# A change to a kernel

A Trainium2 kernel in raw Bass. Each change is traced through the code before it is run; then its result is given, and at the end why.

## The inputs

From the reference program:

~~~python
kernel_name = 'mk_flamingo_gated_d1_seqx_r8_4a3276'
~~~

The reference program's inputs, by name, type and shape:

~~~text
x: float32 [8, 128, 256]
ctx_2048: float32 [8, 128, 256]
g_xattn: float32 [1]
g_ffn: float32 [1]
L0_xattn_wq: float32 [256, 256]
L0_xattn_bq: float32 [256]
L0_xattn_wkv: float32 [512, 256]
L0_xattn_bkv: float32 [512]
L0_xattn_wp: float32 [256, 256]
L0_xattn_bp: float32 [256]
L0_ffn_gate_weight: float32 [64, 256]
L0_ffn_Wg: float32 [64, 176, 256]
L0_ffn_Wu: float32 [64, 176, 256]
L0_ffn_Wd: float32 [64, 256, 176]
L0_ffn_Sg: float32 [352, 256]
L0_ffn_Su: float32 [352, 256]
L0_ffn_Sd: float32 [256, 352]
~~~

## The kernel

This version passes the check below. Parts that the changes do not touch are left out, as marked.

~~~python
import concourse.bass as bass
from concourse import mybir
from contextlib import ExitStack
import numpy as np
P = 128
TILES, TOK, D = 8, 128, 256
T = TILES * TOK
HALF = T // 2
KC = D // P
HEADS, DH = 16, 16
VW = 32
ROWG = 4
HPC = HEADS // KC
EXPERTS, GROUPS, TOPG, TOPK = 64, 8, 3, 6
GSIZE = EXPERTS // GROUPS
CAP = 96
M = 176
MR = M - P
WG = 2 * M
ODD_AT = 64
MAINW = KC * WG + D
MS = 352
# ... lines 23 to 37 stand in the diff
UNIT_BANK = (0, 1, 2, 3, 0, 1, 5, 4)
XQ_BANK = (6, 7, 6, 7)
ST_BANK = 2
Y_BANK = (7,) * (TILES - 2) + (5, 5)
RING = 8
PAIRS = RING // 2
GBUF = 8
OBUF = 8
BEHIND = 4
# ... lines 47 to 49 left out
ROUND = 12582912.0
LOWEST = -87.33
MARK, CHOSEN = 1.0, 2.0
SCALE = 1.0 / float(np.sqrt(DH))
def gated_block(nc, a, out):
# ... lines 55 to 57 left out
    with ctx:
        def sb(name, shape, dt=f32):
            return ctx.enter_context(nc.sbuf_tensor(name, shape, dt))
        def sem(name):
            return ctx.enter_context(nc.semaphore(name))
# ... lines 63 to 65 left out
        parts = dram("parts", (PARTS, D))
        def carver(arena):
            at = [0]
            def cut(n, parts=P):
                at[0] += n
                return arena[0:parts, at[0] - n:at[0]]
            return cut
        stream = sb("stream", [P, 20 * T])
        cut = carver(stream)
        cut(20 * T - 10 * T)
        kEO = cut(KC * TILES * 2 * TOK).rearrange("p (c b j t) -> p c b j t", c=KC, b=TILES, j=2)
        qT = cut(KC * T).rearrange("p (c t) -> p c t", c=KC)
        probs = [cut(HEADS * TOK) for _ in range(2)]
        cut = carver(stream)
        wmain, wrem = [], []
        for _ in range(2):
            wmain += [cut(MAINW) for _ in range(RING)]
            wrem += [cut(D, ODD_AT + MR) for _ in range(PAIRS)]
# ... lines 84 to 91 stand in the diff
        xqT = cut(KC * T).rearrange("p (k t) -> p k t", k=KC)
        w_rows, w_fix = [cut(4 * D).rearrange("p (c h) -> p c h", c=4) for _ in range(2)]
        wkv = cut(KC * 2 * D).rearrange("p (k h) -> p k h", k=KC)
        vpad = cut(TILES * HEADS * VW).rearrange("p (b h e) -> p b h e", b=TILES, h=HEADS)
        headsT = [cut(4 * TOK) for _ in range(2)]
        cut = carver(scratch)
        sact = cut(3 * T)
        sgate = [cut(512) for _ in range(2)]
        key, key2 = [cut(HALF) for _ in range(2)]
        lists = cut(2 * EXPERTS, CAP)
        first, lastm = cut(CAP, CAP), cut(CAP)
        slots = cut(EXPERTS, CAP)
        logit, pexp = [cut(TILES * EXPERTS).rearrange("p (b e) -> p b e", b=TILES) for _ in range(2)]
        eout = cut(TILES * (EXPERTS + 8 - TOPK)).rearrange("p (b e) -> p b e", b=TILES)
        sup = [cut(512) for _ in range(2)]
        gx = [cut(D, CAP) for _ in range(GBUF)]
        rankS = cut(TILES * EXPERTS).rearrange("p (b e) -> p b e", b=TILES)
        third_silu = cut(M, CAP)
        x = sb("x", [P, TILES, D])
        xn = sb("xn", [P, TILES, D])
        xq = sb("xq", [P, TILES, D])
        one_rank = xq[:, 0:2].rearrange("p b h -> p (b h)").rearrange("p (b e) -> p b e", b=TILES)
        ctxT = sb("ctxT", [P, KC, T])
        hT = ctxT
        cut = carver(ctxT[:].rearrange("p k t -> p (k t)"))
# ... lines 117 to 130 left out
        ident = sb("ident", [P, P])
        identb = sb("identb", [P, P], bf16)
        before = sb("before", [P, P])
        beforeb = sb("beforeb", [P, P], bf16)
        lowerb = sb("lowerb", [P, P], bf16)
        onesb = sb("onesb", [P, P], bf16)
        onesf = sb("onesf", [P, P])
        slotc = sb("slotc", [P, 2 + 2 * EXPERTS + 2])
        rowbase, spare = slotc[:, 2:2 + EXPERTS], slotc[:, 2 + EXPERTS:2 + 2 * EXPERTS]
        parity = slotc[:, 2 + 2 * EXPERTS:]
        tokv = xn[:, 0:4].rearrange("p b h -> p (b h)").rearrange("p (i t) -> p i t", i=2)
        zeros = sb("zeros", [P, 2 * D])
# ... lines 143 to 157 left out
        wdiag = sb("wdiag", [P, 2, P])
        wscale = sb("wscale", [P, D])
        oq = sb("oq", [P, TILES, D], bf16)
        oT = [sb(f"oT{i}", [P, KC, P], bf16) for i in range(2)]
        rows = sb("rows", [P, TILES, D])
        cut = carver(rows[:].rearrange("p b h -> p (b h)"))
        gxT = [cut(KC * CAP).rearrange("p (k t) -> p k t", k=KC) for _ in range(2)]
# ... lines 165 to 171 stand in the diff
        rtotal = sb("rtotal", [P, TILES])
        gbest = sb("gbest", [P, TILES, GROUPS + 8 - TOPG])
        gtop = sb("gtop", [P, TILES, 8])
        g8 = sb("g8", [P, TILES, 8])
        e8 = sb("e8", [P, TILES, 8])
        gout = sb("gout", [P, TILES, GROUPS + 8 - TOPG])
        gcap = sb("gcap", [P, TILES, GROUPS])
        cand = sb("cand", [P, TILES, EXPERTS + 8 - TOPK])
        etop = sb("etop", [P, TILES, 8])
        sel = sb("sel", [P, TILES, EXPERTS], bf16)
        selS = sb("selS", [P, HALF], bf16)
        last = sb("last", [P, 4])
        order = sb("order", [2 * EXPERTS, CAP])
        reverse = sb("reverse", [CAP, CAP])
        empty = sb("empty", [CAP, EXPERTS])
        gidx = sb("gidx", [CAP, EXPERTS], u32)
        sidx = sb("sidx", [CAP, EXPERTS], u32)
        sgu = sb("sgu", [P, KC, 2, MS])
        sdn = sb("sdn", [P, 3, D])
        wrank = sb("wrank", [P, TOPK, TILES])
        psum = ctx.enter_context(nc.psum_tensor("psum", [P, 8, 512], f32))
        bank = [psum[:, i] for i in range(8)]
        got_x, got_x2, got_w, got_w2, got_ctx, got_ctx2, got_kv, got_v, got_bias, got_small, got_const, got_gate, got_tokv, got_shared, got_reverse = [
            sem(n) for n in ("got_x", "got_x2", "got_w", "got_w2", "got_ctx", "got_ctx2", "got_kv", "got_v", "got_bias", "got_small", "got_const", "got_gate",
                             "got_tokv", "got_shared", "got_reverse")]
        got_main = [sem(f"got_main{r}") for r in range(2 * RING)]
        got_rows = [sem(f"got_rows{i}") for i in range(GBUF)]
        table_out = sem("table_out")
# ... lines 200 to 206 stand in the diff
        consts_b = sem("consts_b")
        mv_done, bn_done, bn2_done, veps_done, rstd_done, nmr_done, xn_done = [
            sem(n) for n in ("mv_done", "bn_done", "bn2_done", "veps_done", "rstd_done", "nmr_done", "xn_done")]
        xq_done, xqT_psum, xqT_done = sem("xq_done"), sem("xqT_psum"), sem("xqT_done")
        wq_scale, wq_done, w_done, w_psum, wT_done = [sem(n) for n in ("wq_scale", "wq_done", "w_done", "w_psum", "wT_done")]
        unit_psum, unit_done, odd_done, kbias_done = [sem(n) for n in ("unit_psum", "unit_done", "odd_done", "kbias_done")]
        v_psum, v_done = sem("v_psum"), sem("v_done")
        vpad_zero, headsT_done, heads_psum = sem("vpad_zero"), sem("headsT_done"), sem("heads_psum")
        s_psum, max_done, split_done, nm_psum, nm_done, st_psum, exp_done, pv_psum, norm_done, oq_done, att_chain, ors_done, round_done = [
            sem(n) for n in ("s_psum", "max_done", "split_done", "nm_psum", "nm_done", "st_psum", "exp_done",
                             "pv_psum", "norm_done", "oq_done", "att_chain", "ors_done", "round_done")]
        oT_psum, oT_done, y_psum, y1_done, x2_done = [
            sem(n) for n in ("oT_psum", "oT_done", "y_psum", "y1_done", "x2_done")]
        h_done, hT_psum, hT_done, logit_psum, shift_done, pexp_done = [
            sem(n) for n in ("h_done", "hT_psum", "hT_done", "logit_psum", "shift_done", "pexp_done")]
        weight_done, sel_done, selT_psum, key_done, pos_psum, over_done, overT_psum, overT_done = [
            sem(n) for n in ("weight_done", "sel_done", "selT_psum", "key_done", "pos_psum", "over_done",
                             "overT_psum", "overT_done")]
        selS_done, rank_psum, rankS_done, key_made, last_done = [
            sem(n) for n in ("selS_done", "rank_psum", "rankS_done", "key_made", "last_done")]
        slotc_done, lists_done, lists_psum = sem("slotc_done"), sem("lists_done"), sem("lists_psum")
        order_done, slot_psum, idx_done = sem("order_done"), sem("slot_psum"), sem("idx_done")
# ... lines 229 to 238 stand in the diff
        def rem_slot(j):
            return j % (2 * PAIRS)
        units = [("k", 0, 0), ("k", 1, 0), ("k", 0, 1), ("k", 1, 1), ("q", 0, 0), ("q", 1, 0), ("q", 0, 1), ("q", 1, 1)]
        token_rows = lambda t, n: t.rearrange("(a p) h -> p a h", p=P)[:, n]
        block = ctx.enter_context(nc.Block())
        @block.sync
        def _(sp):
            sp.dma_start(x[:, 0:4], a["x"][:, 0:4]).then_inc(got_x, 16)
            sp.dma_start(wkv[:, :, 0:D], a["wkv"][:, :, 0:D]).then_inc(got_kv, 16)
            sp.dma_start(ctxT[:, :, 0:512], a["ctxT"][:, :, 0:512]).then_inc(got_ctx, 16)
            sp.dma_start(x[:, 4:8], a["x"][:, 4:8]).then_inc(got_x2, 16)
            sp.dma_start(w_rows[:, 0:2], a["w_rows"][:, 0:2]).then_inc(got_w, 16)
            sp.dma_start(ctxT[:, :, 512:T], a["ctxT"][:, :, 512:T]).then_inc(got_ctx2, 16)
            sp.dma_start(wkv[:, :, D:2 * D], a["wkv"][:, :, D:2 * D]).then_inc(got_v, 16)
            sp.dma_start(w_rows[:, 2:4], a["w_rows"][:, 2:4]).then_inc(got_w2, 16)
            sp.dma_start(gateT[:], a["gateT"]).then_inc(got_gate, 16)
            sp.dma_start(reverse[:], a["reverse"]).then_inc(got_reverse, 16)
            sp.wait_ge(pool_set, 1)
            sp.dma_start(table[T:ROWS].rearrange("(p a) h -> p (a h)", p=P), zeros[:]).then_inc(table_out, 16)
            sp.dma_start(sgu[:], a["sgu"]).then_inc(got_shared, 16)
            sp.dma_start(sdn[:, 0:2], a["sdn"][0:2 * P].rearrange("(c p) h -> p c h", p=P)).then_inc(got_shared, 16)
            sp.dma_start(sdn[0:SCH[2][1], 2], a["sdn"][2 * P:MS]).then_inc(got_shared, 16)
            def load(e, r):
                sp.dma_start(wmain[r], a["wmain"][e]).then_inc(got_main[r], 16)
            def load_rem(j, r):
                sp.dma_start(wrem[r], a["wrem"][j]).then_inc(got_main[2 * r + 1], 16)
# ... lines 265 to 268 left out
            sp.dma_start(parts[0:TOPK * T].rearrange("(p a b) h -> p a (b h)", p=P, b=2),
                         zeros[:, 0:2 * D].unsqueeze(1).broadcast_to([P, TOPK * T // P // 2, 2 * D])).then_inc(parts_zero, 16)
            sp.wait_ge(oq_done, TILES)
            sp.dma_start(tokv, a["tokv"]).then_inc(got_tokv, 16)
            sp.wait_ge(pv_psum, TILES)
# ... lines 274 to 277 left out
            for b in range(0, TILES, 2):
                sp.wait_ge(h_done, b + 2)
                for n in (b, b + 1):
                    sp.dma_start(table[P * n:P * n + P], rows[:, n]).then_inc(table_out, 16)
            with sp.Fori(0, LAPS) as lap:
                for r in range(2 * RING):
                    if r % 2 == 0:
                        sp.wait_ge(down_psum, lap * (2 * PAIRS) + (r // 2 + 1))
                        sp.nop(nofuse=True)
                    e = bass.ds(lap * (2 * RING) + (2 * RING + r), 1)
                    load_from = a["wmain"][e].squeeze(0)
                    sp.dma_start(wmain[r], load_from).then_inc(got_main[r], 16)
# ... lines 290 to 302 stand in the diff
        def _(pool):
            g = nc.gpsimd
            g.memset(zeros[:], 0.0).then_inc(pool_set, 1)
            g.memset(vpad, 0.0).then_inc(vpad_zero, 1)
            pool.wait_ge(vpad_zero, 1)
            g.memset(vpad[:, :, :, DH:DH + 1], 1.0).then_inc(vpad_zero, 1)
            g.memset(neghalf[:], -0.5).then_inc(pool_set, 1)
            g.memset(onesb[:], 1.0).then_inc(pool_set, 1)
# ... lines 311 to 318 left out
            for i in range(2):
                n = slice(4 * i, 4 * i + 4)
# ... lines 321 to 323 left out
            for i in range(2):
                g.tensor_scalar(w_fix[:, i], w_rows[:, i], wrs[:, i:i + 1], ROUND, ALU.mult, ALU.add).then_inc(wq_done, 1)
            for i in range(2):
                pool.wait_ge(wq_done, 1 + i)
                g.tensor_scalar(w_rows[:, i], w_fix[:, i], ROUND, wsc[:, i:i + 1], ALU.subtract, ALU.mult).then_inc(wq_done, 1)
            pool.wait_ge(got_const, 32)
            g.tensor_copy(identb[:], ident[:]).then_inc(consts_b, 1)
            g.tensor_copy(beforeb[:], before[:]).then_inc(consts_b, 1)
# ... lines 332 to 335 left out
            for b in range(TILES):
                pool.wait_ge(xn_done, b + 1)
                g.tensor_tensor(x[:, b], x[:, b], bvp[:, 1], ALU.add).then_inc(xp_done, 1)
            def residual(m):
                pool.wait_ge(y1_done, m + 1)
                g.tensor_tensor(x[:, m], xq[:, m], x[:, m], ALU.add).then_inc(x2_done, 1)
            def heads_to_int(b):
                pool.wait_ge(ors_done, b + 1)
                g.tensor_scalar(xn[:, b], xq[:, b], ors[:, b:b + 1], ROUND, ALU.mult, ALU.add).then_inc(round_done, 1)
                pool.wait_ge(round_done, b + 1)
                g.tensor_scalar(oq[:, b], xn[:, b], ROUND, None, ALU.subtract).then_inc(oq_done, 1)
# ... lines 347 to 362 left out
            def shared_hidden(u):
                h, c = u // 3, u % 3
                n = SCH[c][1]
                pool.wait_ge(sgate_done, u + 1)
                pool.wait_ge(sup_done, u + 1)
                g.tensor_tensor(sact[0:n, c * T + 512 * h:c * T + 512 * h + 512], sgate[u % 2][0:n], sup[u % 2][0:n], ALU.mult).then_inc(sact_done, 1)
# ... lines 369 to 371 left out
            g.tensor_tensor(key2, selS[:], tokv[:, 1], ALU.mult).then_inc(key_done, 1)
            g.tensor_tensor(first, ident[0:CAP, 0:CAP], slotc[0:CAP, 0:1].broadcast_to([CAP, CAP]), ALU.mult).then_inc(slotc_done, 1)
# ... lines 374 to 377 left out
            def gather(e):
                g.indirect_dma_start(gx[e % GBUF], None, table, bass.IndirectOffsetOnAxis(gidx[:, e:e + 1], 0)).then_inc(got_rows[e % GBUF], 16)
            def scatter(e):
                pool.wait_ge(orow_done, e + 1)
                g.indirect_dma_start(parts, bass.IndirectOffsetOnAxis(sidx[:, e:e + 1], 0), orow[e % OBUF], None).then_inc(out_done[e % OBUF], 16)
            pool.wait_ge(table_out, 16 * (TILES + 1))
            pool.wait_ge(idx_done, 1)
# ... lines 385 to 405 stand in the diff
            act.dma_start(bqk[:], a["bqk"]).then_inc(got_bias, 16)
            act.dma_start(slotc[:], a["consts"][:, 2 * P:]).then_inc(got_bias, 16)
            for i, t in enumerate((ident, before)):
                act.dma_start(t[:], a["consts"][:, P * i:P * i + P]).then_inc(got_const, 16)
            act.dma_start(gates[:], a["gates"].broadcast_to([P, 2])).then_inc(got_small, 16)
            for i in range(2):
                act.dma_start(bvp[:, i], a["bvp"][i:i + 1].broadcast_to([P, D])).then_inc(got_small, 16)
            def unit_out(u):
# ... lines 414 to 417 left out
                else:
                    for j in range(2):
                        s.activation(kEO[:, c, 4 * half:4 * half + 4, j], bank[UNIT_BANK[u]].rearrange("p (b t) -> p b t", b=4), ACT.Identity,
                                     bias=kbias[:, c, j:j + 1], scale=parity[:, j:j + 1]).then_inc((unit_done, odd_done)[j], 1)
            def normalise(b):
                s.activation(xn[:, b], x[:, b], ACT.Identity, bias=nmr[:, b:b + 1], scale=rstd[:, b:b + 1]).then_inc(xn_done, 1)
            def xq_across(j):
                act.wait_ge(xqT_psum, j + 1)
                s.activation(xqT[:, :, 256 * j:256 * j + 256], bank[XQ_BANK[j]][:].rearrange("p (k t) -> p k t", k=KC), ACT.Copy).then_inc(xqT_done, 1)
# ... lines 427 to 437 left out
            s.activation(wqT[:].rearrange("p k (c o) -> p c k o", c=2), bank[4].rearrange("p (c k o) -> p c k o", c=2, k=KC), ACT.Copy).then_inc(wT_done, 1)
# ... lines 439 to 451 left out
            s.activation(wpT[:].rearrange("p k (c o) -> p c k o", c=2), bank[5][:, 0:256].bitcast(bf16).rearrange("p (c k o) -> p c k o", c=2, k=KC), ACT.Copy).then_inc(wT_done, 1)
            def negmax_across(b):
# ... lines 454 to 456 left out
                s.activation(negmaxT[b % 2][:], bank[7][:, 256:256 + TOK // 2].bitcast(bf16), ACT.Copy).then_inc(nm_done, 1)
            def heads_out(b):
# ... lines 459 to 461 left out
                s.activation(headsT[b % 2], bank[6], ACT.Copy).then_inc(headsT_done, 1)
            def heads_row(m):
                act.wait_ge(oT_psum, m + 1)
                s.activation(oT[m % 2][:], bank[6][:, 0:TOK].bitcast(bf16).rearrange("p (k t) -> p k t", k=KC), ACT.Copy).then_inc(oT_done, 1)
            def second_norm(b):
                s.activation(rows[:, b, 0:D], x[:, b], ACT.Identity, bias=nmr[:, b:b + 1], scale=rstd[:, b:b + 1]).then_inc(h_done, 1)
            def h_across(j):
                act.wait_ge(hT_psum, j + 1)
                s.activation(hT[:, :, 256 * j:256 * j + 256], bank[H_BANK[j]][:].rearrange("p (k t) -> p k t", k=KC), ACT.Copy).then_inc(hT_done, 1)
            def silu_gate(u):
                act.wait_ge(sg_psum, u + 1)
                if u >= 2:
                    act.wait_ge(sact_done, u - 1)
                n = SCH[u % 3][1]
                s.activation(sgate[u % 2][0:n], bank[2 * (u % 2)][0:n], ACT.Silu).then_inc(sgate_done, 1)
                s.activation(sup[u % 2][0:n], bank[2 * (u % 2) + 1][0:n], ACT.Copy, scale=tg[0:n, 1:2]).then_inc(sup_done, 1)
            def exponential(b, i):
# ... lines 479 to 481 left out
                s.activation(probs[b % 2].rearrange("p (c r t) -> p r c t", c=KC, r=ROWG)[:, 2 * i:2 * i + 2],
                             psum[:, ST_BANK + 2 * i:ST_BANK + 2 * i + 2].rearrange("p r (c t) -> p r c t", c=KC),
                             ACT.Exp, scale=SCALE).then_inc(exp_done, 1)
# ... lines 485 to 505 left out
            def exponentials(half):
                act.wait_ge(shift_done, half + 1)
                for b in range(4 * half, 4 * half + 4):
                    s.activation(pexp[:, b], logit[:, b], ACT.Exp, accum_out=total[:, b:b + 1]).then_inc(pexp_done, 1)
# ... lines 510 to 519 left out
            s.activation(selS[:], bank[4][:, 0:HALF // 2].bitcast(bf16), ACT.Copy).then_inc(selS_done, 1)
# ... lines 521 to 523 left out
            s.activation(rankS.rearrange("p (h b) e -> p h b e", h=2), bank[6].rearrange("p (b h e) -> p h b e", h=2, e=EXPERTS), ACT.Copy).then_inc(rankS_done, 1)
# ... lines 525 to 527 left out
            s.activation(lists, bank[7][0:CAP, 0:2 * EXPERTS], ACT.Copy).then_inc(lists_done, 1)
            exponentials(0)
            exponentials(1)
            def silu_of(e):
                act.wait_ge(up_psum, e + 1)
                s.activation(silu[e % (LAG + 1)], bank[UP_BANK[e % (LAG + 1)]][0:CAP, 0:M], ACT.Silu).then_inc(silu_done, 1)
            def rows_out(j):
                act.wait_ge(down_psum, j + 1)
                for e in (2 * j, 2 * j + 1):
                    if e >= OBUF:
                        act.wait_ge(out_done[e % OBUF], 16 * (e // OBUF))
                    s.activation(orow[e % OBUF], bank[4 + e % 2][0:CAP, 0:D], ACT.Copy).then_inc(orow_done, 1)
            for e in range(EXPERTS):
# ... lines 541 to 557 stand in the diff
            chain = [0]
            def link(ins):
                chain[0] += 1
                ins.then_inc(dve_chain, 1)
                dve.wait_ge(dve_chain, chain[0])
            def stats(b, done):
                v.bn_stats(stat[:, b], x[:, b]).then_inc(done, 1)
            def norm_scalars(half):
                n = slice(4 * half, 4 * half + 4)
# ... lines 567 to 569 left out
                link(i)
                v.tensor_scalar(veps[:, n], mv[:, n, 1], EPS, None, ALU.add).then_inc(veps_done, 1)
            def norm_shift(half):
                n = slice(4 * half, 4 * half + 4)
                dve.wait_ge(rstd_done, 1 + half)
                v.scalar_tensor_tensor(out=nmr[:, n], in0=mv[:, n, 0], scalar=-1.0, in1=rstd[:, n], op0=ALU.mult, op1=ALU.mult).then_inc(nmr_done, 1)
            def weight_scales(i):
                link(v.tensor_reduce(wamax[:, i:i + 2], w_rows[:, i:i + 2], AX.X, ALU.max, apply_absolute_value=True))
                v.tensor_scalar(wsc[:, i:i + 2], wamax[:, i:i + 2], 1.0 / 127.0, 1e-8, ALU.mult, ALU.max).then_inc(wq_scale, 1)
                dve.wait_ge(wq_scale, i + 1)
                v.reciprocal(wrs[:, i:i + 2], wsc[:, i:i + 2]).then_inc(wq_scale, 1)
            def token_scales(half):
                tiles = range(4 * half, 4 * half + 4)
# ... lines 583 to 589 left out
            def quantise(half):
                for b in range(4 * half, 4 * half + 4):
                    i = v.tensor_scalar(xn[:, b], xn[:, b], qrs[:, b:b + 1], ROUND, ALU.mult, ALU.add)
                    if b % 2:
                        link(i)
                        for n in (b - 1, b):
                            v.tensor_scalar(xq[:, n], xn[:, n], ROUND, qsc[:, n:n + 1], ALU.subtract, ALU.mult).then_inc(xq_done, 1)
# ... lines 597 to 601 left out
            v.tensor_tensor(kbias[:], bqk[:, 2:4].unsqueeze(2).broadcast_to([P, KC, 2]), parity.unsqueeze(1).broadcast_to([P, KC, 2]), ALU.mult).then_inc(kbias_done, 1)
# ... lines 603 to 610 left out
            def values_of(j):
                dve.wait_ge(v_psum, j + 1)
                for b in (2 * j, 2 * j + 1):
                    v.tensor_tensor(vpad[:, b, :, 0:DH], bank[V_BANK[j]][:, D * (b % 2):D * (b % 2) + D].rearrange("p (h d) -> p h d", h=HEADS),
                                    bvp[:, 0].rearrange("p (h d) -> p h d", h=HEADS), ALU.add).then_inc(v_done, 1)
# ... lines 616 to 618 left out
            v.tensor_reduce(pick[:], ident[:].rearrange("p (i h) -> p h i", h=HEADS), AX.X, ALU.max).then_inc(consts_b, 1)
# ... lines 620 to 627 left out
            for j in (2, 3):
                v.tensor_scalar(w_fix[:, j], w_rows[:, j], wrs[:, j:j + 1], ROUND, ALU.mult, ALU.add).then_inc(w_done, 1)
            for i in range(2):
                dve.wait_ge(w_done, 1 + i)
                v.tensor_scalar(wp_int[:, i], w_fix[:, 2 + i], ROUND, None, ALU.subtract).then_inc(w_done, 1)
                v.tensor_scalar(wdiag[:, i], ident[:], wsc[:, 2 + i:3 + i], None, ALU.mult).then_inc(w_done, 1)
            values_of(1)
            dve.wait_ge(tanh_done, 1)
            v.tensor_scalar(bvp[:, 1], bvp[:, 1], tg[:, 0:1], None, ALU.mult).then_inc(tbp_done, 1)
            def maximum(b, i):
                dve.wait_ge(s_psum, b + 1)
                v.tensor_reduce(rowmax[:, b % 2, HPC * i:HPC * (i + 1)].rearrange("p (r n) -> p r n", r=2),
                                psum[:, 2 * i:2 * i + 2].rearrange("p r (n m) -> p r n m", m=TOK), AX.X, ALU.max).then_inc(max_done, 1)
            def split_max(b):
# ... lines 642 to 644 left out
                v.tensor_scalar(negmax[:, u, :, 0:HEADS], four_times, -1.0, None, ALU.mult).then_inc(split_done, 1)
                dve.wait_ge(split_done, 2 * b + 1)
                v.scalar_tensor_tensor(out=negmax[:, u, :, HEADS:2 * HEADS], in0=four_times, scalar=-1.0, in1=negmax[:, u, :, 0:HEADS],
                                       op0=ALU.mult, op1=ALU.subtract).then_inc(split_done, 1)
# ... lines 649 to 651 left out
            def heads_normalised(b, u):
# ... lines 653 to 655 left out
                v.tensor_tensor(xq_flat[:, bass.ds(b * D, D)].rearrange("p (h d) -> p h d", h=HEADS), heads_out[:, :, 0:DH],
                                rden[:, u].unsqueeze(2).broadcast_to([P, HEADS, DH]), ALU.mult).then_inc(norm_done, 1)
# ... lines 658 to 714 left out
            def best_experts(half):
# ... lines 716 to 723 left out
                v.tensor_scalar(sel[:, n], eout[:, n, 0:EXPERTS], CHOSEN, None, ALU.is_equal).then_inc(sel_done, 1)
            def weight_step(i):
# ... lines 726 to 736 left out
                else:
                    v.tensor_reduce(wrank[:, (i - 4) // 2], one_rank, AX.X, ALU.add).then_inc(weight_done, 1)
                    dve.wait_ge(weight_done, (i - 4) // 2 + 1)
# ... lines 740 to 766 left out
            v.tensor_scalar(wscale[:], bank[5][:, 256:512], tg[:, 0:1], None, ALU.mult).then_inc(wT_done, 1)
# ... lines 768 to 777 left out
            v.tensor_scalar(xn[:, b], xq[:, b], ors[:, b:b + 1], ROUND, ALU.mult, ALU.add).then_inc(round_done, 1)
            dve.wait_ge(round_done, b + 1)
            v.tensor_scalar(oq[:, b], xn[:, b], ROUND, None, ALU.subtract).then_inc(oq_done, 1)
# ... lines 781 to 799 left out
            v.tensor_tensor(key, bank[5], selS[:], ALU.mult).then_inc(key_made, 1)
            dve.wait_ge(key_made, 1)
            def round_(r):
                link(v.max(order[:, 8 * r:8 * r + 8], key))
                link(v.match_replace(key, order[:, 8 * r:8 * r + 8], key, 0.0))
            def add_shared(i):
                dve.wait_ge(sd_psum, sum(len(pair) for pair in SD_PAIRS[:i + 1]))
                for b in SD_PAIRS[i]:
                    v.tensor_tensor(x[:, b], bank[SD_AT[b][0]][:, SD_AT[b][1]:SD_AT[b][1] + D], x[:, b], ALU.add).then_inc(base_done, 1)
# ... lines 809 to 812 left out
            link(v.tensor_reduce(last[:, 0:1], key2, AX.X, ALU.max))
            link(v.tensor_scalar(last[:, 1:2], last[:, 0:1], -float(RANK), RANK * (T + 1.0), ALU.mult, ALU.add))
            dve.wait_ge(slotc_done, 1)
            v.scalar_tensor_tensor(out=lastm[:, CAP - 1:CAP], in0=last[:, 0:1], scalar=0.0, in1=last[:, 1:2], op0=ALU.is_gt, op1=ALU.mult).then_inc(last_done, 1)
            dve.wait_ge(slot_psum, 1)
            choice, other = [bank[i][0:CAP, 256:256 + EXPERTS] for i in (7, 0)]
            link(v.tensor_copy(slots, choice))
# ... lines 820 to 830 stand in the diff
                dve.wait_ge(gT_psum, e + 1)
                v.tensor_copy(gxT[e % 2], bank[e % 2][:, 0:KC * CAP].rearrange("p (k t) -> p k t", k=KC)).then_inc(gxT_done, 1)
            def hidden(e):
                dve.wait_ge(silu_done, e + 1)
                v.tensor_tensor(hid[e % (LAG + 1)], silu[e % (LAG + 1)], bank[UP_BANK[e % (LAG + 1)]][0:CAP, M:2 * M], ALU.mult).then_inc(hid_done, 1)
# ... lines 836 to 841 stand in the diff
                if e >= LAG:
                    hidden_across(e - LAG)
# ... lines 844 to 865 stand in the diff
            def unit(u):
                what, c, h = units[u]
                for k in range(KC):
                    w = wkv[:, k, P * c:P * c + P] if what == "k" else wqT[:, k, P * c:P * c + P]
                    src = ctxT if what == "k" else xqT
                    last = t.matmul(bank[UNIT_BANK[u]][:], w, src[:, k, 512 * h:512 * h + 512], start=(k == 0), stop=(k == KC - 1))
# ... lines 872 to 878 left out
            def xq_across(j):
# ... lines 880 to 882 left out
                for k in range(KC):
                    for b in (2 * j, 2 * j + 1):
                        last = t.transpose(bank[XQ_BANK[j]][:, 256 * k + P * (b % 2):256 * k + P * (b % 2) + P], xq[:, b, P * k:P * k + P], ident[:])
# ... lines 886 to 955 left out
            def negmax_across(b):
# ... lines 957 to 961 left out
                t.transpose(bank[7][:, 256:256 + TOK // 2].bitcast(bf16), negmax[:, b % 2].rearrange("p r h -> p (r h)"), identb[:]).then_inc(nm_psum, 1)
# ... lines 963 to 1030 left out
            def shared_up(u, which=(0, 1)):
                h, c = u // 3, u % 3
                m0, n = SCH[c]
# ... lines 1034 to 1091 left out
            pe.wait_ge(sact_done, 3)
# ... lines 1093 to 1097 left out
            t.transpose(bank[7][0:CAP, 0:2 * EXPERTS], order[:], ident[:]).then_inc(lists_psum, 1)
# ... lines 1099 to 1109 left out
            pe.wait_ge(sact_done, 6)
            shared_early(2)
            shared_early(3)
            def rows_across(e):
# ... lines 1114 to 1116 left out
                last.then_inc(gT_psum, 1)
            def up(e):
                slot = main_slot(e)
                loads = 1 + e % 2
                pe.wait_ge(got_main[slot], 16 * loads * (e // (2 * RING) + 1))
                pe.wait_ge(gxT_done, e + 1)
                for k in range(KC):
                    last = t.matmul(bank[UP_BANK[e % (LAG + 1)]][0:CAP, 0:WG], gxT[e % 2][:, k], wgu[slot][:, k], start=(k == 0), stop=(k == KC - 1))
                last.then_inc(up_psum, 1)
            def hidden_across(e):
                rows_at = ODD_AT * (e % 2)
                pe.wait_ge(hid_done, e + 1)
                if e:
                    pe.wait_ge(hidT_done, e)
                t.transpose(bank[6][:, 0:CAP], hid[e % (LAG + 1)][:, 0:P], ident[0:CAP, 0:CAP])
                t.transpose(bank[6][0:rows_at + MR, CAP:2 * CAP], hid[e % (LAG + 1)][:, P - rows_at:M], ident[0:CAP, 0:CAP]).then_inc(hidT_psum, 1)
            def down(j):
                slot = rem_slot(j)
                pe.wait_ge(hidT_done, 2 * j + 2)
                if j:
                    pe.wait_ge(orow_done, 2 * j)
                for e in (2 * j, 2 * j + 1):
                    t.matmul(bank[4 + e % 2][0:CAP, 0:D], hidT[e % 4][:, 0:CAP], wdn[main_slot(e)], start=True, stop=False)
                for e in (2 * j, 2 * j + 1):
                    rows_at = slice(ODD_AT * (e % 2), ODD_AT * (e % 2) + MR)
                    last = t.matmul(bank[4 + e % 2][0:CAP, 0:D], hidT[e % 4][rows_at, CAP:2 * CAP], wrem[slot][rows_at], start=False, stop=True)
# ... lines 1143 to 1149 stand in the diff
                    hidden_across(e - LAG)
                if e + 2 < EXPERTS:
# ... lines 1152 to 1195 stand in the diff
    tok = np.arange(T).reshape(2, 1, HALF)
    tokv = np.repeat(np.stack([RANK * (T - tok), tok + 1], 2), EXPERTS, 1).reshape(P, 2, HALF)
    reverse = np.zeros((CAP, CAP))
    reverse[:CAP - 1, :CAP - 1] = np.eye(CAP - 1)[::-1]
    return c.astype(np.float32), tokv.astype(np.float32), reverse.astype(np.float32)
def kernel(**inputs):
    import concourse.bacc as _bacc
    from concourse.bass_utils import run_bass_kernel_spmd as _run
    g = {k: np.asarray(v) for k, v in inputs.items()}
    n = lambda k: g["L0_" + k]
    lay = np.ascontiguousarray
# ... lines 1207 to 1210 left out
    wgu = np.concatenate([wg, wu], 1).reshape(EXPERTS, WG, KC, P).transpose(0, 3, 2, 1).reshape(EXPERTS, P, KC * WG)
    wrem = np.zeros((EXPERTS // 2, ODD_AT + MR, D), wdn.dtype)
    wrem[:, 0:MR], wrem[:, ODD_AT:] = wdn[0::2, P:], wdn[1::2, P:]
    arrays = {
        "x": lay(g["x"].transpose(1, 0, 2)),
        "ctxT": chunks(g["ctx_2048"].reshape(T, D).T),
        "wkv": chunks(n("xattn_wkv").T),
        "w_rows": lay(np.concatenate([n("xattn_wq").reshape(2, P, D), n("xattn_wp").reshape(2, P, D)]).transpose(1, 0, 2)),
# ... lines 1219 to 1236 left out
~~~

## The check

Each version is built for the chip and then run in the instruction-level simulator with its race detector on. The run must end, and the outputs must be finite and agree with the reference within bounds. A version can fail by a data race, a semaphore race, a deadlock, NaN or inf, wrong values, a read of memory that it has not written, or a refusal by the build. The simulator fills memory that was never written with NaN and refuses most reads of bytes that still belong to an earlier tile.

## Change 1, to the kernel above

~~~diff
--- before.py
+++ after.py
@@ -23,15 +23,15 @@
 SCH = [(0, 128), (128, 128), (256, 96)]
 ROWS = T + 2 * P
 RANK = 16
-SUMMED = 3
-ON_PE = 2
-SUM_BANK = (4, 5, 6, 7, 0, 1, 2, 3)
+PE_TILES, DVE_TILES = (0, 1, 4, 5), (2, 3, 6, 7)
+SUM_BANK = {0: 1, 1: 2, 4: 3, 5: 7}
+CORR_AT = {2: (4, 0), 3: (4, D), 6: (5, 0), 7: (5, D)}
+CORR_STEP = 4
 LASTROW = TOPK * T + EXPERTS * CAP
 PARTS = LASTROW + EXPERTS
 LOGIT_BANK = (7, 6)
-SD_AT = ((4, 0), (4, D), (5, 0), (5, D), (3, 0), (3, D), (6, 0))
-SD_PAIRS = ((2, 3), (0, 1), (4, 5), (6,))
-EARLY_SD = len(SD_AT)
+SD_AT = ((4, 0), (4, D), (5, 0), (5, D), (3, 0), (3, D), (6, 0), (6, D))
+SD_PAIRS = ((2, 3), (0, 1), (4, 5), (6, 7))
 NORM2 = ((0, 4), (4, 7), (7, 8))
 H_BANK = (0, 1, 4, 5)
 V_BANK = (5, 4, 6, 7)
@@ -84,8 +84,8 @@
         wgu = [w[:, 0:KC * WG].rearrange("p (k m) -> p k m", k=KC) for w in wmain]
         wdn = [w[:, KC * WG:] for w in wmain]
         cut = carver(stream)
-        ranked = [cut(TOPK * D) for _ in range(TILES)]
-        overT = cut(T, EXPERTS)
+        ranked = [cut(TILES * D).rearrange("p (b h) -> p b h", b=TILES) for _ in range(TOPK)]
+        overT = cut(TILES // 2 * P).rearrange("p (i t) -> p i t", t=P)
         over = cut(TILES * EXPERTS).rearrange("p (b e) -> p b e", b=TILES)
         scratch = sb("scratch", [P, 10880])
         cut = carver(scratch)
@@ -165,7 +165,10 @@
         hid = [cut(M, CAP) for _ in range(LAG + 1)]
         silu = [cut(M, CAP) for _ in range(LAG)] + [third_silu]
         hidT = [cut(2 * CAP) for _ in range(4)]
-        lastrow = gx[0][0:EXPERTS]
+        lastrow = xq[:, 6]
+        more = xq[:, 2:6].rearrange("p b h -> p (b h)").rearrange("p (i t) -> p i t", t=P)
+        room = scratch[:, 3 * T:3 * T + 16 * P].rearrange("p (i t) -> p i t", t=P)
+        wdiag_of = lambda k, i: room[:, 4 * k + i] if k < 4 else more[:, 4 * (k - 4) + i]
         gateT = sb("gateT", [P, KC, EXPERTS])
         lmax = sb("lmax", [P, TILES])
         total = sb("total", [P, TILES])
@@ -200,7 +203,7 @@
         parts_zero = sem("parts_zero")
         out_done = [sem(f"out_done{i}") for i in range(OBUF)]
         got_last = sem("got_last")
-        got_ranked = [sem(f"got_ranked{b}") for b in range(TILES)]
+        got_ranked = [sem(f"got_ranked{k}") for k in range(TOPK + 1)]
         stored = sem("stored")
         pool_set, dve_chain = sem("pool_set"), sem("dve_chain")
         tanh_done, tbp_done, xp_done = sem("tanh_done"), sem("tbp_done"), sem("xp_done")
@@ -229,10 +232,10 @@
         sup_done = sem("sup_done")
         sg_psum, sgate_done, sact_done, sd_psum, base_done = [
             sem(n) for n in ("sg_psum", "sgate_done", "sact_done", "sd_psum", "base_done")]
-        gT_psum, gxT_done, up_psum, silu_done, hid_done, hidT_psum, hidT_done, down_psum, scaled_done, orow_done, sidx_done = [
+        gT_psum, gxT_done, up_psum, silu_done, hid_done, hidT_psum, hidT_done, down_psum, orow_done, sidx_done = [
             sem(n) for n in ("gT_psum", "gxT_done", "up_psum", "silu_done", "hid_done", "hidT_psum", "hidT_done", "down_psum",
-                             "scaled_done", "orow_done", "sidx_done")]
-        corr_psum, sum_done, y_done, part_done, xr_done = [sem(n) for n in ("corr_psum", "sum_done", "y_done", "part_done", "xr_done")]
+                             "orow_done", "sidx_done")]
+        corr_psum, sum_done, y_psum2, y_done, diag_done = [sem(n) for n in ("corr_psum", "sum_done", "y_psum2", "y_done", "diag_done")]
         LAPS = EXPERTS // (2 * RING) - 1
         def main_slot(e):
             return e % (2 * RING)
@@ -290,13 +293,21 @@
                     if r % 2:
                         j = bass.ds(lap * (2 * PAIRS) + (2 * PAIRS + r // 2), 1)
                         sp.dma_start(wrem[r // 2], a["wrem"][j].squeeze(0)).then_inc(got_main[r], 16)
-            for i in range(OBUF):
-                sp.wait_ge(out_done[i], 16 * (EXPERTS // OBUF))
-            sp.dma_start(lastrow, parts[LASTROW:LASTROW + EXPERTS]).then_inc(got_last, 16)
-            for b in range(TILES):
-                sp.dma_start(ranked[b], parts[TOPK * TOK * b:TOPK * TOK * (b + 1)].rearrange("(p k) h -> p (k h)", k=TOPK)).then_inc(got_ranked[b], 16)
-            for b in range(TILES):
-                sp.wait_ge(y_done, b + 1)
+            def rank_rows(k):
+                return parts[T * k:T * k + T].rearrange("(p b) h -> p b h", b=TILES)
+            first_final = EXPERTS - TOPK
+            for e in range(first_final - OBUF + 1, first_final):
+                sp.wait_ge(out_done[e % OBUF], 16 * (e // OBUF + 1))
+            for k in range(TOPK):
+                e = first_final + k
+                sp.wait_ge(out_done[e % OBUF], 16 * (e // OBUF + 1))
+                if k < TOPK - 1:
+                    sp.dma_start(ranked[k], rank_rows(k)).then_inc(got_ranked[k], 16)
+            for i in range(2):
+                half = slice(TILES // 2 * i, TILES // 2 * (i + 1))
+                sp.dma_start(ranked[TOPK - 1][:, half], rank_rows(TOPK - 1)[:, half]).then_inc(got_ranked[TOPK - 1 + i], 16)
+            for i, b in enumerate(DVE_TILES):
+                sp.wait_ge(sum_done, (TOPK + 1 - 1) * len(DVE_TILES) + i + 1)
                 sp.dma_start(out[b], xn[:, b]).then_inc(stored, 16)
             sp.wait_ge(stored, 16 * TILES)
         @block.gpsimd
@@ -385,21 +396,14 @@
             for e in range(GBUF):
                 gather(e)
             pool.wait_ge(parts_zero, 16)
-            pool.wait_ge(sidx_done, 1)
             for e in range(EXPERTS + BEHIND):
                 if e + GBUF < EXPERTS:
                     pool.wait_ge(gT_psum, e + 1)
                     gather(e + GBUF)
+                if e == BEHIND:
+                    pool.wait_ge(sidx_done, 1)
                 if e >= BEHIND:
                     scatter(e - BEHIND)
-            pool.wait_ge(weight_done, TOPK)
-            pool.wait_ge(base_done, EARLY_SD)
-            for b in range(TILES):
-                pool.wait_ge(got_ranked[b], 16)
-                part = ranked[b][:, D * (TOPK - 1):TOPK * D]
-                g.tensor_scalar(part, part, wrank[:, TOPK - 1, b:b + 1], None, ALU.mult).then_inc(part_done, 1)
-                pool.wait_ge(part_done, b + 1)
-                g.tensor_tensor(x[:, b], x[:, b], part, ALU.add).then_inc(xr_done, 1)
         @block.scalar
         def _(act):
             s = nc.scalar
@@ -541,17 +545,28 @@
                 silu_of(e)
                 if e % 2 == 0 and e >= LAG + 2:
                     rows_out((e - LAG - 2) // 2)
+                first_diag = EXPERTS - len(PE_TILES) * TOPK
+                if e >= first_diag and e % 2:
+                    if e == first_diag + 1:
+                        act.wait_ge(weight_done, TOPK)
+                        act.wait_ge(sact_done, 6)
+                    for n in (e - first_diag - 1, e - first_diag):
+                        k, i = n // len(PE_TILES), n % len(PE_TILES)
+                        b = PE_TILES[i]
+                        s.activation(wdiag_of(k, i), ident[:], ACT.Copy, scale=wrank[:, k, b:b + 1]).then_inc(diag_done, 1)
             for j in range(EXPERTS // 2 - 2, EXPERTS // 2):
                 rows_out(j)
             act.wait_ge(overT_psum, 1)
-            for j in range(2):
-                s.activation(overT[:, 512 * j:512 * j + 512], bank[4 + j][0:EXPERTS], ACT.Copy).then_inc(overT_done, 1)
-            act.wait_ge(weight_done, TOPK)
-            for b in range(TILES):
-                act.wait_ge(got_ranked[b], 16)
-                for k in range(SUMMED, SUMMED + ON_PE):
-                    part = ranked[b][:, D * k:D * k + D]
-                    s.activation(part, part, ACT.Copy, scale=wrank[:, k, b:b + 1]).then_inc(scaled_done, 1)
+            s.activation(overT, bank[6].rearrange("p (i t) -> p i t", t=P), ACT.Copy).then_inc(overT_done, 1)
+            for e in range(EXPERTS - OBUF, EXPERTS):
+                act.wait_ge(out_done[e % OBUF], 16 * (e // OBUF + 1))
+            for i in range(2):
+                act.dma_start(lastrow[EXPERTS * i:EXPERTS * i + EXPERTS], parts[LASTROW:LASTROW + EXPERTS]).then_inc(got_last, 16)
+            for i, b in enumerate(PE_TILES):
+                act.wait_ge(y_psum2, i + 1)
+                s.activation(xn[:, b], bank[SUM_BANK[b]][:, 0:D], ACT.Copy).then_inc(y_done, 1)
+                act.wait_ge(y_done, i + 1)
+                act.dma_start(out[b], xn[:, b]).then_inc(stored, 16)
         @block.vector
         def _(dve):
             v = nc.vector
@@ -820,11 +835,6 @@
             link(v.scalar_tensor_tensor(out=empty[:], in0=slots, scalar=0.0, in1=other, op0=ALU.is_equal, op1=ALU.mult))
             link(v.tensor_tensor(slots, slots, empty[:], ALU.add))
             v.tensor_scalar(gidx[:], slots, -1.0 / RANK, T + 0.4, ALU.mult, ALU.add).then_inc(idx_done, 1)
-            link(v.scalar_tensor_tensor(out=empty[:], in0=slots, scalar=0.0, in1=spare[0:CAP], op0=ALU.is_equal, op1=ALU.mult))
-            dve.wait_ge(idx_done, 1)
-            link(v.scalar_tensor_tensor(out=slots, in0=gidx[:], scalar=float(RANK + TOPK), in1=slots, op0=ALU.mult, op1=ALU.add))
-            link(v.scalar_tensor_tensor(out=slots, in0=slots, scalar=slotc[0:CAP, 0:1], in1=rowbase[0:CAP], op0=ALU.mult, op1=ALU.add))
-            v.tensor_tensor(sidx[:], slots, empty[:], ALU.add).then_inc(sidx_done, 1)
             for i in range(len(SD_PAIRS)):
                 add_shared(i)
             def rows_across(e):
@@ -836,6 +846,24 @@
             def hidden_across(e):
                 dve.wait_ge(hidT_psum, e + 1)
                 v.tensor_copy(hidT[e % 4], bank[6][:, 0:2 * CAP]).then_inc(hidT_done, 1)
+            tile_of = lists[:, 0:EXPERTS]
+            def row_step(i):
+                if i == 0:
+                    link(v.scalar_tensor_tensor(out=empty[:], in0=slots, scalar=0.0, in1=spare[0:CAP], op0=ALU.is_equal, op1=ALU.mult))
+                    dve.wait_ge(idx_done, 1)
+                    link(v.scalar_tensor_tensor(out=slots, in0=gidx[:], scalar=float(RANK), in1=slots, op0=ALU.mult, op1=ALU.add))
+                    link(v.tensor_scalar(tile_of, gidx[:], 1.0 / TOK, -(TOK - 1.0) / (2 * TOK), ALU.mult, ALU.add))
+                elif i == 1:
+                    link(v.tensor_scalar(tile_of, tile_of, ROUND, None, ALU.add))
+                    link(v.tensor_scalar(tile_of, tile_of, ROUND, 1.0 - TOK * TILES, ALU.subtract, ALU.mult))
+                    link(v.scalar_tensor_tensor(out=tile_of, in0=gidx[:], scalar=float(TILES), in1=tile_of, op0=ALU.mult, op1=ALU.add))
+                elif i == 2:
+                    link(v.tensor_scalar(slots, slots, float(RANK * T), float(T), ALU.subtract, ALU.mult))
+                    link(v.tensor_tensor(slots, slots, tile_of, ALU.add))
+                else:
+                    link(v.scalar_tensor_tensor(out=slots, in0=slots, scalar=slotc[0:CAP, 0:1], in1=rowbase[0:CAP], op0=ALU.mult, op1=ALU.add))
+                    v.tensor_tensor(sidx[:], slots, empty[:], ALU.add).then_inc(sidx_done, 1)
+            ROW_STEPS = 4
             for e in range(2):
                 rows_across(e)
             for e in range(EXPERTS):
@@ -844,22 +872,26 @@
                 if e + 2 < EXPERTS:
                     rows_across(e + 2)
                 hidden(e)
+                if e < ROW_STEPS:
+                    row_step(e)
                 if e % 2 and e > RING and (e - RING) // 2 < WEIGHT_STEPS:
                     weight_step((e - RING) // 2)
             for e in range(EXPERTS - LAG, EXPERTS):
                 hidden_across(e)
             dve.wait_ge(pos_psum, 1)
-            v.scalar_tensor_tensor(out=over, in0=bank[6].rearrange("p (b e) -> p b e", b=TILES), scalar=CAP - 1.0, in1=pexp, op0=ALU.is_ge, op1=ALU.mult).then_inc(over_done, 1)
-            for b in range(TILES):
-                dve.wait_ge(got_ranked[b], 16)
-                for k in range(SUMMED):
-                    if k == 0:
-                        dve.wait_ge(xr_done, b + 1)
-                    v.scalar_tensor_tensor(out=xn[:, b], in0=ranked[b][:, D * k:D * k + D], scalar=wrank[:, k, b:b + 1], in1=xn[:, b] if k else x[:, b],
-                                           op0=ALU.mult, op1=ALU.add).then_inc(sum_done, 1)
-                    dve.wait_ge(sum_done, SUMMED * b + k + 1)
-                dve.wait_ge(corr_psum, b + 1)
-                v.tensor_tensor(xn[:, b], xn[:, b], bank[SUM_BANK[b]][:, 0:D], ALU.add).then_inc(y_done, 1)
+            v.scalar_tensor_tensor(out=over, in0=bank[0].rearrange("p (b e) -> p b e", b=TILES), scalar=CAP - 1.0, in1=pexp, op0=ALU.is_ge, op1=ALU.mult).then_inc(over_done, 1)
+            for step in range(TOPK + 1):
+                k = step - (step > CORR_STEP)
+                for i, b in enumerate(DVE_TILES):
+                    if step:
+                        dve.wait_ge(sum_done, (step - 1) * len(DVE_TILES) + i + 1)
+                    if step == CORR_STEP:
+                        dve.wait_ge(corr_psum, 1)
+                        at, col = CORR_AT[b]
+                        v.tensor_tensor(xn[:, b], xn[:, b], bank[at][:, col:col + D], ALU.add).then_inc(sum_done, 1)
+                    else:
+                        dve.wait_ge(got_ranked[k + (k == TOPK - 1 and b >= TILES // 2)], 16)
+                        v.scalar_tensor_tensor(out=xn[:, b], in0=ranked[k][:, b], scalar=wrank[:, k, b:b + 1], in1=xn[:, b] if step else x[:, b], op0=ALU.mult, op1=ALU.add).then_inc(sum_done, 1)
         @block.tensor
         def _(pe):
             t = nc.tensor
@@ -1143,7 +1175,7 @@
                 last.then_inc(down_psum, 1)
             for e in range(2):
                 rows_across(e)
-            pe.wait_ge(base_done, EARLY_SD)
+            pe.wait_ge(base_done, TILES)
             for e in range(EXPERTS):
                 up(e)
                 if e >= LAG:
@@ -1152,44 +1184,57 @@
                     rows_across(e + 2)
                 if e % 2 == 0 and e >= LAG + 2:
                     down((e - LAG - 2) // 2)
+            def positions(tiles):
+                for b in tiles:
+                    dst = bank[0][:, EXPERTS * b:EXPERTS * b + EXPERTS]
+                    for c in range(b):
+                        t.matmul(dst, onesb[:], sel[:, c], start=(c == 0), stop=False)
+                    last = t.matmul(dst, beforeb[:], sel[:, b], start=(b == 0), stop=True)
+                return last
+            positions(range(6))
             hidden_across(EXPERTS - 2)
             down(EXPERTS // 2 - 2)
             hidden_across(EXPERTS - 1)
+            positions(range(6, TILES)).then_inc(pos_psum, 1)
             down(EXPERTS // 2 - 1)
-            for b in range(TILES):
-                dst = bank[6][:, EXPERTS * b:EXPERTS * b + EXPERTS]
-                for c in range(b):
-                    t.matmul(dst, onesb[:], sel[:, c], start=(c == 0), stop=False)
-                last = t.matmul(dst, beforeb[:], sel[:, b], start=(b == 0), stop=True)
-            last.then_inc(pos_psum, 1)
-            pe.wait_ge(orow_done, EXPERTS)
-            pe.wait_ge(sact_done, 6)
             def sum_bank(b):
                 return bank[SUM_BANK[b]][:, 0:D]
-            for b in range(EARLY_SD, TILES):
-                for c, (m0, n) in enumerate(SCH):
-                    t.matmul(sum_bank(b), sact[0:n, c * T + P * b:c * T + P * b + P], sdn[0:n, c], start=(c == 0), stop=False)
-                if b == EARLY_SD:
-                    pe.wait_ge(over_done, 1)
-                    for i in range(TILES):
-                        last = t.transpose(bank[4 + i // 4][0:EXPERTS, P * (i % 4):P * (i % 4) + P], over[:, i], ident[:])
-                    last.then_inc(overT_psum, 1)
-            pe.wait_ge(got_last, 16)
-            pe.wait_ge(overT_done, 2)
-            for b in range(TILES):
-                t.matmul(sum_bank(b), overT[:, P * b:P * b + P], lastrow, start=(b < EARLY_SD), stop=False)
-            for b in range(TILES):
-                pe.wait_ge(scaled_done, ON_PE * (b + 1))
-                for i in range(ON_PE):
-                    k = SUMMED + i
-                    last = t.matmul(sum_bank(b), ident[:], ranked[b][:, D * k:D * k + D], start=False, stop=(i == ON_PE - 1))
-                last.then_inc(corr_psum, 1)
+            def add_rank(k):
+                for i, b in enumerate(PE_TILES):
+                    pe.wait_ge(got_ranked[k + (k == TOPK - 1 and b >= TILES // 2)], 16)
+                    last = t.matmul(sum_bank(b), wdiag_of(k, i), ranked[k][:, b], start=False, stop=(k == TOPK - 1))
+                    if k == TOPK - 1:
+                        last.then_inc(y_psum2, 1)
+            def overflow(b, dst, start):
+                half = slice(EXPERTS * (b % 2), EXPERTS * (b % 2) + EXPERTS)
+                return t.matmul(dst, overT[half, b // 2], lastrow[half], start=start, stop=start)
+            for b in PE_TILES:
+                t.matmul(sum_bank(b), ident[:], x[:, b], start=True, stop=False)
+            pe.wait_ge(over_done, 1)
+            pe.wait_ge(hidT_done, EXPERTS)
+            for i in range(TILES // 2):
+                last = t.transpose(bank[6][:, P * i:P * i + P], over[:, 2 * i:2 * i + 2].rearrange("p b e -> p (b e)"), ident[:])
+            last.then_inc(overT_psum, 1)
+            pe.wait_ge(diag_done, len(PE_TILES) * TOPK)
+            for k in range(3):
+                add_rank(k)
+            pe.wait_ge(overT_done, 1)
+            pe.wait_ge(got_last, 32)
+            pe.wait_ge(orow_done, EXPERTS)
+            for b in DVE_TILES:
+                last = overflow(b, bank[CORR_AT[b][0]][:, CORR_AT[b][1]:CORR_AT[b][1] + D], True)
+            last.then_inc(corr_psum, 1)
+            add_rank(3)
+            for b in PE_TILES:
+                overflow(b, sum_bank(b), False)
+            for k in range(4, TOPK):
+                add_rank(k)
 def constants():
     slot = np.arange(P)
     notlast = np.where(slot == CAP - 1, 0.0, 1.0)
-    rowbase = np.full((P, EXPERTS), -float(RANK * T))
+    rowbase = np.zeros((P, EXPERTS))
     rowbase[CAP - 1] = LASTROW + np.arange(EXPERTS)
-    spare = slot[:, None] + CAP * np.arange(EXPERTS)[None] + 0.0
+    spare = TOPK * T - TILES + slot[:, None] + CAP * np.arange(EXPERTS)[None] + 0.0
     spare[CAP - 1:] = 0.0
     odd = (slot // DH % 2).astype(np.float64)
     c = np.concatenate([np.eye(P), np.triu(np.ones((P, P)), 1), notlast[:, None], 1 - notlast[:, None], rowbase, spare, 1 - odd[:, None], odd[:, None]], 1)
~~~

### Trace

1. Hunks in order.
- Constants: `PE_TILES`/`DVE_TILES`, `SUM_BANK` {0:1, 1:2, 4:3, 5:7}, `CORR_AT` in banks 4 and 5, `SD_AT` gains (6, D), last pair becomes (6, 7).
- `stream` carve: six `ranked[k]` of 2048 columns, `overT` 512, `over` 512.
- `lastrow` = `xq[:, 6]`; `more` = `xq[:, 2:6]`; `room` = `scratch` columns 3072..5120.
- Semaphores: 7 `got_ranked`; `scaled_done`, `part_done`, `xr_done` go; `y_psum2`, `diag_done` come.
- SP: rank loads staged on `out_done`; stores four tiles.
- Pool: `sidx_done` wait moves to e == BEHIND; summing removed.
- ACT: 24 diagonals, `overT` copy, `lastrow` loads, four stores.
- DVE: `row_step`, `over` from bank 0, seven-step sum.
- PE: positions in bank 0, sums in PSUM, K=64 `overflow`.
- Constants: `rowbase`, `spare`.

2. Row arithmetic. The old formula gave 22·tok + 16(T−tok) + r − 16T = 6·tok + r, so a filled slot holds 16(T−tok) + r. New step 0: 16·gidx + slots = 16T + r. `tile_of` = tok/128 − 127/256, between b−0.496 and b+0.496, and `ROUND` makes it b. Times (1−1024) is −1023b; adding 8(128b+p) gives 8p+b. Then (slots−16T)·T = r·T, final r·T+8p+b. `rank_rows(k)` reads "(p b) h" from T·k, which agrees. All values are exact in fp32.

3. Empty slots: gidx = T = 1024, tile 8, `tile_of` = 8192−8184 = 8, slots = 8. `spare` starts with TOPK·T − TILES, so sidx = 6T + slot + 96e, below `LASTROW`. Slot 95 is multiplied by 0 and gets `LASTROW + e`, spare 0. The indices stay inside `parts`.

4. Who uses `lists` when `tile_of` overwrites it? The slot matmuls read it, and DVE has passed `dve.wait_ge(slot_psum, 1)`. `idx_done` is waited before `gidx` is read, and each row step is linked. Closed.

5. Could Pool and DVE deadlock over `sidx_done`? At e=4 Pool has issued gathers 0..12 and waits for DVE's trip 3. That needs experts 0..3 and rows 4, 5, all gathered. `rows_out` does not wait on scatters until e=8. No cycle.

6. Does a rank load come too early? SP waits for 51..57, covering seven slots, then 58+k. With six chosen of 64 and ascending ranks, rank k lies at expert 58+k or below. The rank matmul lines are left out, so the direction of rank is not printed. Counts: e=51 wants 112 on `out_done[3]`; scatter 59 cannot add early, because `rows_out` waits for 112 before making `orow` 59. Later scatters write other rows. The passing kernel already keeps several scatters into `parts` in flight.

7. Aliases in `stream`: `wmain[0..7]` 0..7680, `wrem[0..3]` to 8704, `wmain[8..15]` to 16384, then `wrem[4..7]`. `ranked[0]` covers experts 48..50 and loads after 58. `ranked[3]` covers 54, 55 and wrem 0, 1. `ranked[4]` (8192..10240) covers wrem 2, 3 and experts 56, 57, after 62. `ranked[5]` (10240..12288) covers 57..59, after 63. `over` (12800..13312) lies in slot 12, expert 60, whose last reader is `down(30)`. `pos_psum` is raised by a later PE matmul, and matmuls complete in program order. `overT` covers 59 and 60, later still. Closed.

8. Diagonals. e = 41, 43, ..., 63 is 12 trips of two: n = 0,1 first and 22,23 last, so `diag_done` reaches 24. `room` is exactly `sgate`, `key`, `key2`, ending where `lists` begins (5120). `sact_done` 6 frees `sgate`; `weight_done` TOPK comes from DVE after its key reads. `more` holds 1024 columns, eight diagonals. The weight steps are partly unseen, but finish on DVE before ACT needs them: `WEIGHT_STEPS` is unprinted, and 3 + 2·6 = 15 steps would end at e=37, before ACT's wait at 41.

9. PSUM at the tail. `positions(range(6))` writes bank 0; `up(62)` waited `gxT_done` 63, so DVE has left it. The sums overwrite banks 1, 2, 3, 7 after `hidden_across(63)` waited `hid_done` 64, which covers the silu and up reads; `gxT_done` 64 covers bank 1. Bank 6 is rewritten after `hidT_done` 64, banks 4 and 5 after `orow_done` 64. Each sum bank has one start, `ident @ x`, then only start=False matmuls, so no bits are cleared midway.

10. Does DVE read its own `x[:, b]` unordered in step 0? `base_done` 8 is waited by PE, whose later `pos_psum` DVE waits for. That orders the write. Pair (6, 7) shares bank 6, and `add_shared(3)` waits for eight `sd_psum`; the PE body is unseen but driven by the same tables.

11. `overflow`: transposing tiles 2i, 2i+1 puts tile b on partitions 64(b%2).., matching `half`. `lastrow` is loaded on both halves, waited as 32, after all 64 scatters. Tiles 2 and 3 both write bank 4, from row halves 0..63 and 64..127, back to back; 6 and 7 do so in bank 5. The Trainium skill's PSUM page says that writes from different row tiles may not access one bank together, and measured a collision. That is a real chip hazard. Whether the simulator's detector relates two matmuls of one engine is not stated; the same skill says matmuls start and complete in program order. The second start clears bits only, and the first group is already finished, so the values hold under in-order execution. This stays open as a risk.

12. Final sums. Steps 0..3 use k=0..3, step 4 the correction, steps 5, 6 use k=4, 5. Each after step 0 waits (step−1)·4+i+1. SP waits 25..28. `got_ranked[5]` serves tiles 0..3 and [6] tiles 4..7. `stored` receives 8·16. ACT waits `overT_psum` before loading `lastrow`, and PE raises it without needing `lastrow`, so there is no cycle.

13. Weighing: indices, aliases, counts and waits close. The riskiest new accesses are the staged rank loads, closed by the `out_done` waits for 51..58+k, and the row-half pairs of step 11, the only unclosed place. A pass is the likelier forecast, with a PSUM bank conflict as the alternative.

Verdict before the run: it passes the check (chance of passing: 73 in 100).

### Result

The version failed with a data race.

~~~text
PsumBankConflict: PSUM bank conflict (core 0): PE WRITE(psum) and the earlier PE WRITE(psum) both use PSUM bank 4, partitions 0-31, and nothing orders them: the earlier instruction is PE instruction #1245 and engine PE is only synchronized with PE instructions through #1232. PSUM collision: two Tensor Engine matmuls from different row tiles (stationary operands at SBUF partitions 0 and 64, tiling mode 64x128) write the same PSUM bank quadrant (partitions 0-127 and 0-127) without ordering. The PE array runs different row tiles of one tiling mode concurrently; on trn2 this is NRT error 1004 (PSUM_COLLISION) at 4 or more fp32 columns per matmul and silently wrong sums at 1-2 columns.
Prior Instruction I-4361 :  PE Matmult wait:S[orow_done]>=64 out=[dt.float32@psum_set+2048:[[4096, 128], [1, 256]]] in=[dt.float32@xq_set+1536:[[2048, 64], [1, 256]], dt.float32@stream_set+12416:[[20480, 64], [1, 128]]] start_tensor_calc=True stop_tensor_calc=True tile_size=(64, 128) tile_position=(0, 0) 
Current Instruction I-4362 :  PE Matmult out=[dt.float32@psum_set+2304:[[4096, 128], [1, 256]]] in=[dt.float32@xq_set+132608:[[2048, 64], [1, 256]], dt.float32@stream_set+1323136:[[20480, 64], [1, 128]]] start_tensor_calc=True stop_tensor_calc=True tile_size=(64, 128) tile_position=(64, 0) 
~~~

## Trying a fix

Step 11 found this fault. I-4361 is `overflow` for tile 2 at SBUF partition 0, and I-4362 is tile 3 at partition 64; `CORR_AT` puts both in bank 4. Tiles 6 and 7 repeat it in bank 5. Each bank needs one row half, so banks must follow parity.

~~~diff
--- before.py
+++ after.py
@@ -26,5 +26,5 @@
 PE_TILES, DVE_TILES = (0, 1, 4, 5), (2, 3, 6, 7)
 SUM_BANK = {0: 1, 1: 2, 4: 3, 5: 7}
-CORR_AT = {2: (4, 0), 3: (4, D), 6: (5, 0), 7: (5, D)}
+CORR_AT = {2: (4, 0), 3: (5, 0), 6: (4, D), 7: (5, D)}
 CORR_STEP = 4
 LASTROW = TOPK * T + EXPERTS * CAP
~~~

Bank 4 now takes only tiles 2 and 6 from partitions 0-63, bank 5 only 3 and 7 from 64-127. DVE finds its columns through the same table. `overflow` for `PE_TILES` uses four separate banks between full-height matmuls, a mix of heights that `down` already has in the passing kernel. Space and counts stay the same. The main risk is a later fault that this stop hid, such as the loads of the last ranks or the final stores. Chance of passing: 88 in 100.

The patched version passed the check.

The pass confirms that splitting the banks by parity clears the reported pair, and that nothing later fails this check; the patched version was not run on a chip. The patch cures the fault without an added wait and keeps the whole change. The one edit also mends tiles 6 and 7. "Each bank needs one row half" is too strong: a wait between the two halves would also serve.

## Why change 1 failed

The rule that decides the case comes from the Trainium skill's PSUM page: different row tiles of one tiling mode may not write one bank × quadrant together, and software must order them.

Before the change, `overT` and `lastrow` lay on partitions 0-63 alone, and `SUM_BANK` gave each tile a bank of its own.

A chip would be harmed: the page measured a collision error at 4 or more columns, and these matmuls have 256.

The trace in hindsight. Step 11 found the exact pair and the exact rule, then left it open: "Whether the simulator's detector relates two matmuls of one engine is not stated". It leaned on matmuls starting and completing in program order, and concluded that "the values hold under in-order execution". That order does not keep the two writes apart in time. The PSUM page makes row tiles an explicit exception, with a measured error, and the check names a race as a failure. The rule was enough to forecast a failure, so step 13's "A pass is the likelier forecast" and the verdict's 73 in 100 weighed it too lightly.

The kept code showed the safe layout: `down` also reads row halves 0 and `ODD_AT`, but writes `bank[4 + e % 2]`, so bank and row tile change together. The patched version gives the `DVE_TILES` corrections that same pairing, and its pass showed no second fault.

To carry over. When a change splits matmuls over row tiles, such as K=64 on partitions 0-63 and 64-127, list each output's bank and quadrants beside its row tile. Writes from two different row tiles of one tiling mode into one bank × quadrant need a wait or an explicit drain between them, or separate banks or quadrants, even on disjoint columns and one queue.
